# Filler transposes that keep the tensor engine busy: more places in the slot schedule, and a new choice of accumulator-bank half and wait

A Trainium2 kernel in raw Bass, reviewed for correctness before it was run.

## The reference

~~~python
import numpy as np
import jax
import jax.numpy as jnp
def _softmax(x, axis=-1):
    return jax.nn.softmax(x, axis=axis)
def _gelu(x):
    return jax.nn.gelu(x, approximate=True)
def _silu(x):
    return jax.nn.silu(x)
def _sigmoid(x):
    return jax.nn.sigmoid(x)
def _layernorm(x, axis=-1, eps=1e-05):
    m = jnp.mean(x, axis=axis, keepdims=True)
    v = jnp.var(x, axis=axis, keepdims=True)
    return (x - m) / jnp.sqrt(v + eps)
def _scatter_add(tgt, idx, src, axis=0):
    return tgt.at[idx].add(src)
def _segment_sum(src, seg, n):
    return jax.ops.segment_sum(src, seg, n)
kernel_name = 'mk_xattn_ffn_d1_seqx_r4_8b3185'
def setup_inputs(seed: int=0):
    np.random.seed(seed)
    _w = jnp.asarray
    def _rec_inputs():
        import jax
        import jax.numpy as jnp
        _rk = jax.random.key(seed)
        x = 7.22e-05 + 1 * jax.random.normal(jax.random.fold_in(_rk, 1), (4, 512, 512), jnp.float32)
        _lenS = 512 - jax.random.randint(jax.random.fold_in(_rk, 7), (4,), 0, max(1, 512 // 4) + 1, jnp.int32)
        _lenS2 = 512 - jax.random.randint(jax.random.fold_in(_rk, 8), (4,), 0, max(1, 512 // 4) + 1, jnp.int32)
        _ctx_512P = jax.random.normal(jax.random.fold_in(_rk, 11), (4, 16, 128), jnp.float32)
        _ctx_512c = jax.random.dirichlet(jax.random.fold_in(_rk, 511), 0.3 * jnp.ones((16,), jnp.float32), (4, 512))
        _ctx_512t = jnp.einsum('bsk,bkd->bsd', _ctx_512c, _ctx_512P)
        _ctx_512t = _ctx_512t * jax.lax.rsqrt(jnp.mean(jnp.square(_ctx_512t)) + 1e-12) * 0.953939
        ctx_512 = -0.000514642 + 1.00011 * (_ctx_512t + 0.3 * jax.random.normal(jax.random.fold_in(_rk, 611), (4, 512, 128), jnp.float32))
        return (x, ctx_512)
    x, ctx_512 = _rec_inputs()
    def _L0_xattn_setup():
        import jax, jax.numpy as jnp
        import numpy as np
        N_HEADS = 16
        N_KV_HEADS = 4
        ROPE_THETA = 10000.0
        EPS = 1e-05
        def _rms_norm(x, w):
            var = jnp.mean(x * x, axis=-1, keepdims=True)
            return x * jax.lax.rsqrt(var + EPS) * w
        def _rope_sin_cos(T, head_dim, dtype):
            inv_freq = 1.0 / ROPE_THETA ** (jnp.arange(0, head_dim, 2, dtype=jnp.float32) / head_dim)
            t = jnp.arange(T, dtype=jnp.float32)
            freqs = jnp.outer(t, inv_freq)
            emb = jnp.concatenate([freqs, freqs], -1)
            return (jnp.sin(emb).astype(dtype)[None, None], jnp.cos(emb).astype(dtype)[None, None])
        def _rotate_half(x):
            h = x.shape[-1] // 2
            x1, x2 = (x[..., :h], x[..., h:])
            return jnp.concatenate([-x2, x1], axis=-1)
        key = jax.random.key(seed)
        ks = jax.random.split(key, 6)
        B, T, C = (2, 512, 512)
        Ckv = C // N_HEADS * N_KV_HEADS
        return {'q': jax.random.normal(ks[0], (B, T, C), jnp.float32), 'k': jax.random.normal(ks[1], (B, T, Ckv), jnp.float32), 'v': jax.random.normal(ks[2], (B, T, Ckv), jnp.float32), 'q_norm_w': jnp.ones((C,), jnp.float32), 'k_norm_w': jnp.ones((Ckv,), jnp.float32), 'w_out': jax.random.normal(ks[3], (C, C), jnp.float32) * C ** (-0.5)}
    _L0_xattn_all = _L0_xattn_setup()
    _L0_xattn_in = {k: v for k, v in _L0_xattn_all.items() if k in ('q_norm_w', 'k_norm_w', 'w_out')}
    del _L0_xattn_all
    def _L0_ffn_setup():
        import jax, jax.numpy as jnp
        import numpy as np
        H = 512
        I = 256
        K = 8
        E = 128
        TOPK = 4
        EPS = 1e-08
        key = jax.random.key(seed)
        ks = jax.random.split(key, 10)
        s = 0.02
        return {'x': jax.random.normal(ks[0], (4, 512, H), jnp.float32), 'w_router': jax.random.normal(ks[1], (H, E), jnp.float32) * s, 'w_gate': jax.random.normal(ks[2], (H, K * I), jnp.float32) * s, 'w_up': jax.random.normal(ks[3], (H, K * I), jnp.float32) * s, 'w_down': jax.random.normal(ks[4], (I, H), jnp.float32) * s, 'amplitudes': jax.random.normal(ks[5], (E, K, 2), jnp.float32) * 0.1, 'expert_scale': jnp.ones((E,), jnp.float32), 'shared_w_gate': jax.random.normal(ks[6], (H, 2 * I), jnp.float32) * s, 'shared_w_up': jax.random.normal(ks[7], (H, 2 * I), jnp.float32) * s, 'shared_w_down': jax.random.normal(ks[8], (2 * I, H), jnp.float32) * s}
    _L0_ffn_all = _L0_ffn_setup()
    _L0_ffn_in = {k: v for k, v in _L0_ffn_all.items() if k in ('w_router', 'w_gate', 'w_up', 'w_down', 'amplitudes', 'expert_scale', 'shared_w_gate', 'shared_w_up', 'shared_w_down')}
    del _L0_ffn_all
    return {'x': x, 'ctx_512': ctx_512, 'L0_xattn_q_norm_w': _L0_xattn_in['q_norm_w'], 'L0_xattn_k_norm_w': _L0_xattn_in['k_norm_w'], 'L0_xattn_w_out': _L0_xattn_in['w_out'], 'L0_ffn_w_router': _L0_ffn_in['w_router'], 'L0_ffn_w_gate': _L0_ffn_in['w_gate'], 'L0_ffn_w_up': _L0_ffn_in['w_up'], 'L0_ffn_w_down': _L0_ffn_in['w_down'], 'L0_ffn_amplitudes': _L0_ffn_in['amplitudes'], 'L0_ffn_expert_scale': _L0_ffn_in['expert_scale'], 'L0_ffn_shared_w_gate': _L0_ffn_in['shared_w_gate'], 'L0_ffn_shared_w_up': _L0_ffn_in['shared_w_up'], 'L0_ffn_shared_w_down': _L0_ffn_in['shared_w_down']}
def reference(x, ctx_512, L0_xattn_q_norm_w, L0_xattn_k_norm_w, L0_xattn_w_out, L0_ffn_w_router, L0_ffn_w_gate, L0_ffn_w_up, L0_ffn_w_down, L0_ffn_amplitudes, L0_ffn_expert_scale, L0_ffn_shared_w_gate, L0_ffn_shared_w_up, L0_ffn_shared_w_down):
    import jax
    import jax.numpy as jnp
    def _L0_xattn_ref(q, k, v, q_norm_w, k_norm_w, w_out):
        import jax, jax.numpy as jnp
        import numpy as np
        N_HEADS = 16
        N_KV_HEADS = 4
        ROPE_THETA = 10000.0
        EPS = 1e-05
        def _rms_norm(x, w):
            var = jnp.mean(x * x, axis=-1, keepdims=True)
            return x * jax.lax.rsqrt(var + EPS) * w
        def _rope_sin_cos(T, head_dim, dtype):
            inv_freq = 1.0 / ROPE_THETA ** (jnp.arange(0, head_dim, 2, dtype=jnp.float32) / head_dim)
            t = jnp.arange(T, dtype=jnp.float32)
            freqs = jnp.outer(t, inv_freq)
            emb = jnp.concatenate([freqs, freqs], -1)
            return (jnp.sin(emb).astype(dtype)[None, None], jnp.cos(emb).astype(dtype)[None, None])
        def _rotate_half(x):
            h = x.shape[-1] // 2
            x1, x2 = (x[..., :h], x[..., h:])
            return jnp.concatenate([-x2, x1], axis=-1)
        B, T, C = q.shape
        hd = C // N_HEADS
        g = N_HEADS // N_KV_HEADS
        q = _rms_norm(q, q_norm_w)
        k = _rms_norm(k, k_norm_w)
        q = q.reshape(B, T, N_HEADS, hd).transpose(0, 2, 1, 3)
        k = k.reshape(B, T, N_KV_HEADS, hd).transpose(0, 2, 1, 3)
        v = v.reshape(B, T, N_KV_HEADS, hd).transpose(0, 2, 1, 3)
        sin, cos = _rope_sin_cos(T, hd, q.dtype)
        q = q * cos + _rotate_half(q) * sin
        k = k * cos + _rotate_half(k) * sin
        qg = q.reshape(B, N_KV_HEADS, g, T, hd)
        scale = 1.0 / jnp.sqrt(jnp.asarray(hd, q.dtype))
        scores = jnp.einsum('bgnqd,bgkd->bgnqk', qg, k) * scale
        causal = jnp.tril(jnp.ones((T, T), bool))
        scores = jnp.where(causal, scores, jnp.asarray(-1e+30, scores.dtype))
        attn = jax.nn.softmax(scores, axis=-1)
        out = jnp.einsum('bgnqk,bgkd->bgnqd', attn, v)
        out = out.reshape(B, N_HEADS, T, hd).transpose(0, 2, 1, 3).reshape(B, T, C)
        return out @ w_out.T
    def _L0_ffn_ref(x, w_router, w_gate, w_up, w_down, amplitudes, expert_scale, shared_w_gate, shared_w_up, shared_w_down):
        import jax, jax.numpy as jnp
        import numpy as np
        H = 512
        I = 256
        K = 8
        E = 128
        TOPK = 4
        EPS = 1e-08
        B, S, _ = x.shape
        T = B * S
        xt = x.reshape(T, H)
        probs = jax.nn.softmax(xt @ w_router, axis=-1)
        topk_p, topk_idx = jax.lax.top_k(probs, TOPK)
        topk_w = topk_p / (jnp.sum(topk_p, axis=-1, keepdims=True) + EPS)
        gate = (xt @ w_gate).reshape(T, K, I)
        up = (xt @ w_up).reshape(T, K, I)
        basis = jax.nn.silu(gate) * up
        p = amplitudes[..., 0] ** 2 + amplitudes[..., 1] ** 2
        mix = p / (jnp.sum(p, axis=-1, keepdims=True) + EPS)
        mix_sel = mix[topk_idx]
        mixed = jnp.einsum('tek,tki->tei', mix_sel, basis)
        down = jnp.einsum('tei,ih->teh', mixed, w_down)
        coeff = topk_w * expert_scale[topk_idx]
        out = jnp.einsum('teh,te->th', down, coeff)
        shared = jax.nn.silu(xt @ shared_w_gate) * (xt @ shared_w_up) @ shared_w_down
        out = out + shared
        return out.reshape(B, S, H)
    x = x + _L0_xattn_ref(_layernorm(x, axis=-1), ctx_512, ctx_512, L0_xattn_q_norm_w, L0_xattn_k_norm_w, L0_xattn_w_out)
    x = x + _L0_ffn_ref(_layernorm(x, axis=-1), L0_ffn_w_router, L0_ffn_w_gate, L0_ffn_w_up, L0_ffn_w_down, L0_ffn_amplitudes, L0_ffn_expert_scale, L0_ffn_shared_w_gate, L0_ffn_shared_w_up, L0_ffn_shared_w_down)
    return x
_drawn_inputs = setup_inputs
def setup_inputs(seed=0):
    import zlib
    import numpy as np
    out = dict(_drawn_inputs(seed))
    spreads = {'L0_xattn_q_norm_w': (1.0, 0.2),
     'L0_xattn_k_norm_w': (1.0, 0.2),
     'L0_ffn_expert_scale': (1.0, 0.6)}
    factors = {'L0_ffn_w_router': 8.0,
     'L0_ffn_w_gate': 4.757,
     'L0_ffn_w_up': 4.648,
     'L0_ffn_w_down': 4.638,
     'L0_ffn_amplitudes': 8.0,
     'L0_ffn_shared_w_gate': 3.042,
     'L0_ffn_shared_w_up': 2.96,
     'L0_ffn_shared_w_down': 2.981}
    for name, (base, spread) in spreads.items():
        noise = np.random.default_rng([zlib.crc32(name.encode()), seed]).standard_normal(out[name].shape)
        drawn = base * np.exp(spread * noise) if base else spread * noise
        out[name] = jnp.asarray(drawn.astype(out[name].dtype))
    for name, factor in factors.items():
        out[name] = (out[name] * factor).astype(out[name].dtype)
    return out
~~~

## The kernel before

This version passed the check below.

Parts that the change does not touch are left out, as marked.

~~~python
import math
from contextlib import ExitStack
import concourse.bass as bass
from concourse import mybir
SPAN = ((7, 6), (4, 8), (4, 8), (4, 9))
FIRST, LAST = -40, 248
CORE = dict(split=-1, inverse=0, maxima=0, spread=1, second_pass=3, inverse_turn=5,
            values=(6, 8), high=1)
LEAD = dict(inverse=-1, spread=1, second_pass=4, inverse_turn=5, values=(9, None), high=0)
FIRST_TILES = dict(
    rope=(-34, -32, -20, -12, -7, 6, 8, 14, 19, 24), turn=(-17, -13, -8, -1, 6, 12, 15, 21, 29, 31),
    stack=((), (), (), (), (7, 7, 7, 13), (17, 29), (16, 18, 18, 19), (22,) * 4, (30,) * 4, (35,) * 4))
SECOND_TILES = dict(
    rope=(-21, -17, -13, -9, -5, -2, 0, 7, 12, 17), turn=(-16, -12, -6, -5, -1, 4, 8, 12, 17, 21),
    stack=((-14, -8), (-11, -11, -10, -9), (-5, -4, -3, -2), (1, 1, 2, 3), (5, 5, 6, 6),
           (7, 8), (9, 10, 11, 12), (13, 14, 15, 16), (18, 19, 20, 21), (24, 25, 26, 27)))
LATER_TILES = dict(
    rope=(-26, -19, -15, -12, -8, -5, -1, 7, 12, 17), turn=(-21, -15, -12, -9, -3, 4, 8, 12, 17, 21),
    stack=((-20, -16), (-14, -13, -12, -11), (-8, -7, -6, -5), (0, 1, 2, 3), (5, 5, 6, 6),
           (7, 8), (9, 10, 11, 12), (13, 14, 15, 16), (18, 19, 20, 21), (24, 25, 26, 27)))
THROUGH_DRAM = (5,)
OWN_PLACE = 6
ROPE_DVE = (0, 1, 2)
APART = 3
STACKED_IN_PAIR = (1,)
PREP = dict(key_squares=(-39, 4, -29, -10), key_scale=(-36, 5, -26, -7), query_scale=(-35, 7, -23, -6))
SPLIT, LAST_SPLIT = dict(high=(3, 2), low=(2, 1)), dict(high=(5, 4), low=(4, 3))
MOMENTS = (-39, -38, 4, 5, -33, -27, -13, -9)
CONTEXT, STORED = -46, 0
ROPE3 = (-33, -32, -15, -9)
START = (32, 56, 80, 104, 128, 152, 176, 200, 222)
UNREAD_FIRST = 26, 5, 4, 7
UNREAD_AFTER_TURN = {-17: (5, 4, 5), -13: (6, 5, 5, 4)}
UNREAD = {-5: dict(scores=6), 1: dict(scores=6)}
ROUTER_SPLIT, DOWN_SPLIT = (33, 35), 62
HIGH_DVE, EARLIER_LOW, LATER_RESIDUAL = {1: 36}, {1: (3, 2)}, START[0] + 2
LOADS, XLOAD, SELECT = (-7, 2, -3), 8, 1
PROJECT, LATE, SHARED, DOWN, UNITS = 0, ((2, 6), (4, 7), (6, 9)), 8, 10, 12
TILE_AT = dict(scales=(1, 3), normalize=(2, 4), turn_x=(3, 5), route=(6, 7))
PAIR_AT = dict(choose=8, keep=9, coefficients=9, turn_choice=10, mix=12)
BEFORE_AT = dict(turn_down=(8, 9))
def filler_slots():
    table = {}
    for p, start in enumerate(START):
        for i in range(2):
            if p < len(START) - 1:
                table[start + PROJECT + i] = "project", "wo", 2 * p + i
                table[start + SHARED + i] = "unit", 8, 2 * p + i
                for w in range(6):
                    table[start + UNITS + 2 * w + i] = "unit", w, 2 * p + i
            if p:
                for at, w in LATE:
                    table[start + at + i] = "unit", w, 2 * p - 2 + i
                table[start + DOWN + i] = "down", "ws", 2 * p - 2 + i
    return table
def attention_and_mixture_kernel(nc, x, ctx_in, q_norm_w, k_norm_w, w_out, w_router, w_units, w_down,
                                 shared_w_down, amplitudes, expert_scale, rope, out):
    F32, F32R, BF16 = mybir.dt.float32, mybir.dt.float32r, mybir.dt.bfloat16
    ALU, ACT, AX = mybir.AluOpType, mybir.ActivationFunctionType, mybir.AxisListType
    P = 128
    B, T, C = x.shape
    KVW = ctx_in.shape[2]
    D = rope.shape[3]
    HALF = D // 2
    KV = KVW // D
    G = C // D // KV
    TT = T // P
    NT = B * TT
    KC = C // P
    NC = B * KV
    NH = NC * G
    NE = w_router.shape[2]
    NW = w_units.shape[0]
    I = w_units.shape[3] // 2
    NK = amplitudes.shape[1]
    NS = NW - NK
    KD, KS = w_down.shape[1], shared_w_down.shape[1]
    ND = KD + KS
    DW = ND // 2 * P
    PARTS = (0, 1), (2, 3)
    TOPK = 4
    EPS = 1e-5
    EPS_FFN = 1e-8
    SCALE = 1.0 / math.sqrt(D)
    FAR = 1e30
    MAXROW = 3 * D
    ROWS = MAXROW + 2
    H = 2
    TH = TT // H
    Q = T // H
    NU = NC * H
    QR, KR, SR, AR, PR, XR, WR = 3, 6, 3, 4, 4, 3, 3
    NB = KV + 1
    W8, W9 = NK, NK + 1
    U0 = 3
    POOL_LOW = (3,)
    f32 = lambda ap: ap.bitcast(F32)
    heads = lambda ap: ap.rearrange("p t (h d) -> p t h d", d=D)
    def xt(g):
        return g % (XR * TT)
    common = ExitStack()
    with common:
        def sb(name, shape, dt=F32):
            return common.enter_context(nc.sbuf_tensor(name, shape, dt))
        x1 = sb("x1", [P, XR * TT, C])
        ct = sb("ct", [P, 2, TT, KVW])
        rope_t = sb("rope_t", [P, 2, TT, D])
        csq = sb("csq", [P, 2, 2, 2, TH, D])
        rw_b, r2_b = sb("rw_b", [P, TH, P]), sb("r2_b", [P, TH, P])
# ... lines 110 to 115 left out
        q_st, k_st = sb("q_st", [ROWS, QR, G, Q], F32R), sb("k_st", [ROWS, KR, T], F32R)
        pr, scores = sb("pr", [P, PR, G * Q]), sb("scores", [P, AR, T])
        mx, sums, rinv = (sb(n, [P, 2, TH, G]) for n in ("mx", "sums", "rinv"))
        mhl, m_t = sb("mhl", [P, 2, TH, 2 * G], F32R), sb("m_t", [2 * G, Q], F32R)
        rrep, r_t = sb("rrep", [P, TH, P]), sb("r_t", [P, 2, Q])
        o_h = sb("o_h", [P, KV, T], F32R)
        mask_qk = sb("mask_qk", [P, T])
        ident = sb("ident", [P, P])
        w_h, wd_h = sb("w_h", [P, WR, KC, 2 * I], F32R), sb("wd_h", [P, KD, C], F32R)
        t_h, t_l = sb("t_h", [P, KC, T], F32R), sb("t_l", [P, KC, T], F32R)
        xn = sb("xn", [P, C])
        with ExitStack() as before:
            early = before.enter_context(nc.sbuf_tensor("early", [P, 2, G, TH * (TH + 1) // 2 * P], F32))
        macc, hs8, hs9 = sb("macc", [P, TT, I]), sb("hs8", [P, 2, I]), sb("hs9", [P, 2, I])
        th, gb = sb("th", [P, 2, I]), sb("gb", [P, 2, I])
        with ExitStack() as before:
            r3 = before.enter_context(nc.sbuf_tensor("r3", [P, 2, TH * G, 3, D], F32))
            rw_v, r2_v = (before.enter_context(nc.sbuf_tensor(n, [P, TH, P], F32)) for n in ("rw_v", "r2_v"))
# ... lines 134 to 142 left out
        def in_place(names, dt):
            with ExitStack() as stack:
                shapes = [P, WR, KC, 2 * I], [P, KD, C], [P, KC, 2 * NE], [P, KV, T]
                return [stack.enter_context(nc.sbuf_tensor(n, shape, dt)) for n, shape in zip(names, shapes)]
        w_l, wd_l, rt_w, o_l = in_place(("w_l", "wd_l", "rt_w", "o_l"), F32R)
        w_raw, wd_raw, rt_raw, att = in_place(("w_raw", "wd_raw", "rt_raw", "att"), F32)
        def bank(name, banks=1):
            return common.enter_context(nc.psum_tensor(name, [P, 512 * banks], F32))
        pair = bank("pair", 2)
        s_bank = [bank(f"s{i}") for i in range(SR)]
        o_bank = bank("o_bank")
        u_bank = [bank("u0"), bank("u1")]
        turned_copy = nc.dram_tensor("turned_copy", [H * NB, 2, D, G, Q], F32).ap()
        def sem(name):
            return common.enter_context(nc.semaphore(name))
# ... lines 158 to 185 left out
        s_pb, s_ex, s_sel, s_pv = (sem(n) for n in ("pass_b", "exp", "exp_masked", "value_product"))
        s_att, s_oh, s_ol = sem("attended"), sem("out_high"), sem("out_low")
        s_proj, s_x1 = sem("projected"), sem("residual")
        s_ampq, s_mixs = sem("amp_step"), sem("mix_table")
# ... lines 190 to 234 left out
        def maxima_in(s, first):
            u = of_later_span(s, "maxima")
            return u if u is not None and (u < H * KV) == first else None
        def of_span(s, name):
# ... lines 239 to 305 left out
        def splits(s, name):
            def ahead_of(i):
                if name == "low" and i in EARLIER_LOW:
                    return EARLIER_LOW[i]
                return (SPLIT if i < len(chunks) - 1 else LAST_SPLIT)[name]
            return [(i, k) for i, at in enumerate(chunk_slot) for ks, ahead in zip(((0, 1), (2, 3)), ahead_of(i))
                    if s == at - ahead for k in ks]
# ... lines 313 to 401 left out
        def weights_split(i, k):
            if k in POOL_LOW:
                return s_wlp, i * len(POOL_LOW) + sum(j in POOL_LOW for j in range(k + 1))
            return s_wl, i * (KC - len(POOL_LOW)) + sum(j not in POOL_LOW for j in range(k + 1))
        def high_made(i, k):
            if i in HIGH_DVE:
# ... lines 408 to 425 left out
        def short_products(s):
            found = []
            if (u := of_span(s, "inverse_turn")) is not None:
                found.append(("inverse", u))
            if (g := mixture(s, "route")) is not None:
                found.append(("route", g))
            found += [("scores", u * G * TH + m) for u, m in first_pass_tiles(s)[:1] if not apart(u * G * TH + m)]
            if (u := maxima_in(s, first=True)) is not None:
                found.append(("maxima", u - KV))
            for n in tiles_in(s, "turn"):
                if n > U0:
                    found.append(("turn", n))
            found += [("scores", u * G * TH + m) for u, m in first_pass_tiles(s)[1:] if not apart(u * G * TH + m)]
            if (u := maxima_in(s, first=False)) is not None:
                found.append(("maxima", u - KV))
            if (p := routing(s, "turn_choice")) is not None:
                found.append(("choice", p))
# ... lines 443 to 450 left out
        short_no = {f: i for i, f in enumerate(shorts)}
        short_read = dict(maxima=s_mout, turn=s_tl, inverse=s_rout, scores=s_max, x=s_txl, route=s_lg,
                          choice=s_cfo, mix=s_wt, down=s_dl)
        def short(kind, i):
# ... lines 455 to 465 left out
        def scores_bank(i):
            return u_bank[i // APART % 2] if apart(i) else short("scores", i)
        def scores_free(i):
            if not apart(i):
                return short_free("scores", i)
            return (s_max, i - 2 * APART + 1) if apart(i - 2 * APART) else stacks_read[False]
        def masked_scores(u, m):
            h, j, t, i = span(u)[1], m // TH, m % TH, u * G * TH + m
            if u < KV:
                return early[:, u % 2, j, t * (t + 1) // 2 * P:(t + 1) * (t + 2) // 2 * P]
            return scores[:, i % AR, 0:(h * TH + t + 1) * P]
        def load_chunk(e, i):
            p, w = chunks[i]
# ... lines 479 to 484 left out
        def sync_engine(e):
# ... lines 486 to 553 left out
            for s in slots:
                for n in tiles_in(s - STORED, "turn"):
                    if through_dram(n):
                        store_turned(n)
                for i in range(WR, len(chunks)):
                    if s == chunk_slot[i - WR] + 2:
                        load_chunk(e, i)
# ... lines 561 to 573 left out
                if s == LOADS[2]:
                    first_weights()
                if (u := of_later_span(s, "maxima")) is not None:
                    rows(u)
                if s - 1 in fillers and fillers[s - 1][0] == "down":
# ... lines 579 to 588 left out
        def pool_engine(e):
            e.memset(half_neg[:], -0.5).then_inc(s_small, 1)
            e.memset(ident[:], 0.0)
            e.memset(lg[:, :, :, NE:NE + 8], -1.0)
            e.memset(top4[:], -1.0).then_inc(s_sent, 1)
            e.memset(mask_qk[:], 0.0).then_inc(s_zero, 1)
            e.wait_ge(s_zero, 1)
            e.affine_select(out=ident[:], in_=ident[:], compare_op=ALU.not_equal, fill=1.0, base=0,
                            pattern=[[-1, P]], channel_multiplier=1)
            tri = mask_qk[:, T - P:T]
# ... lines 599 to 750 left out
        def scalar_engine(e):
# ... lines 752 to 760 left out
            def turned_high(n):
                e.wait_ge(s_turn, n + 1)
                for m in [m for m in range(U0 + 1, n) if m % 2 == n % 2 and OWN_PLACE not in (m, n)][-1:]:
                    for s, v in turned_read(m):
                        e.wait_ge(s, v)
                e.activation(turned(n)[0], short("turn", n)[:, 0:Q], ACT.Copy).then_inc(s_th, 1)
            def stacked_high(n):
                for i, (turned, done) in enumerate(((s_turn_a, s_th_a), (s_turn, s_th))):
# ... lines 769 to 771 left out
            def maxima_out(u):
                e.wait_ge(s_mt, u - KV + 1)
                if u > KV:
                    e.wait_ge(*max_rows(u - 1))
                e.activation(m_t[:], short("maxima", u - KV)[0:2 * G, 0:Q], ACT.Copy).then_inc(s_mout, 1)
            def row_sum(u, m):
                h, j, t, i = span(u)[1], m // TH, m % TH, u * G * TH + m
# ... lines 779 to 784 left out
            def inverse_out(u):
                e.wait_ge(s_rt1, u + 1)
                if u >= 2:
                    e.wait_ge(s_att, u - 1)
                e.activation(r_t[:, u % 2, :], short("inverse", u)[:, 0:Q], ACT.Copy).then_inc(s_rout, 1)
            def exponential(u, k):
                n = step_no(u, k)
# ... lines 792 to 799 left out
            def out_high(u):
                b, h, kv = span(u)
                e.wait_ge(s_att, u + 1)
                e.activation(o_h[:, kv, h * Q:(h + 1) * Q], att[:, kv, h * Q:(h + 1) * Q], ACT.Copy).then_inc(s_oh, 1)
            def normalize(n):
# ... lines 805 to 818 left out
            def logits_low(g):
                e.wait_ge(s_route, g + 1)
                if g >= 4:
                    e.wait_ge(s_prob, g // 2 - 1)
                e.activation(ex[:, g // 2 % 2, g % 2, :], short("route", g)[:, NE:2 * NE], ACT.Copy).then_inc(s_lgl, 1)
            def router_exp(p):
                r = p % 2
# ... lines 826 to 848 left out
            e.wait_ge(s_mask, 1)
            e.activation(k_st[MAXROW:ROWS, :, :], ident[MAXROW:ROWS, 0:1].unsqueeze(2).broadcast_to([ROWS - MAXROW, KR, T]),
                         ACT.Identity, scale=0.0, bias=1.0).then_inc(s_ones, 1)
            def high(n):
# ... lines 853 to 856 left out
            for s in slots:
                if (u := maxima_in(s, first=True)) is not None:
                    maxima_out(u)
                for u in attended_before(s):
                    out_high(u)
                for n in tiles_in(s, "turn"):
                    high(n)
                if (u := of_span(s, "inverse_turn")) is not None:
                    inverse_out(u)
                if s - 1 in fillers and fillers[s - 1][0] == "unit":
                    tanh(fillers[s - 1])
                if (g := mixture(s, "route")) is not None:
                    logits_low(g)
                if (g := mixture(s, "normalize")) is not None:
# ... lines 871 to 896 left out
        def vector_engine(e):
# ... lines 898 to 982 left out
            def turned_low(n):
                e.wait_ge(s_th, n + 1)
                high, low = turned(n)
                e.tensor_tensor(low, short("turn", n)[:, 0:Q], f32(high), ALU.subtract
                                ).then_inc(s_tl, 1)
            def stacked_low(n):
# ... lines 989 to 1007 left out
            def maxima_split(u):
# ... lines 1009 to 1015 left out
                e.scalar_tensor_tensor(lo, mx[:, r], -1.0, f32(hi), ALU.mult, ALU.subtract).then_inc(s_mlo, 1)
            def inverse(u):
                e.wait_ge(s_sum, (u + 1) * G * TH)
                if u >= 2:
                    e.wait_ge(s_rrep, u - 1)
                e.reciprocal(rinv[:, u % 2], sums[:, u % 2]).then_inc(s_rinv, 1)
            def attended(u):
# ... lines 1023 to 1026 left out
                if hb >= H:
                    e.wait_ge(s_proj, (hb - H + 1) * TH)
                e.tensor_tensor(att[:, kv, h * Q:(h + 1) * Q], o_bank[:, u % 2 * Q:(u % 2 + 1) * Q],
                                r_t[:, u % 2, :], ALU.mult).then_inc(s_att, 1)
            def residual(f):
                n = f[2]
# ... lines 1033 to 1072 left out
            def logits(g):
                p, r = g // 2, g // 2 % 2
                e.wait_ge(s_lgl, g + 1)
                if p >= 2 and g % 2 == 0:
                    e.wait_ge(s_coef, p - 1)
                e.tensor_tensor(lg[:, r, g % 2, 0:NE], short("route", g)[:, 0:NE], ex[:, r, g % 2, :], ALU.add).then_inc(s_lg, 1)
                if g % 2:
                    e.wait_ge(s_lg, g + 1)
# ... lines 1081 to 1152 left out
                e.wait_ge(s_ga, n + 1)
                e.scalar_tensor_tensor(to, th[:, n % 2, :], scale, gate_v, ALU.mult, ALU.mult).then_inc(s_gb, 1)
            def down_low(g, k):
                e.wait_ge(s_dh, 2 * g + k + 1)
                e.tensor_tensor(d_l[:, g % 2, k * DW:(k + 1) * DW], short("down", 2 * g + k)[:, 0:DW],
                                f32(d_h[:, g % 2, k * DW:(k + 1) * DW]), ALU.subtract).then_inc(s_dl, 1)
            def finish(f):
                g = f[2]
                xs = x1[:, xt(g), :]
                e.wait_ge(s_down, g + 1)
                e.tensor_tensor(xs, xs, u_bank[filler_no[f] % 2][:], ALU.add).then_inc(s_done, 1)
            def low(n):
                if n <= U0:
                    stacked_low(n)
                else:
                    turned_low(n)
            evict = dict(unit=gate, project=residual, down=finish)
            for s in slots:
                for u, m in first_pass_tiles(s)[:1]:
                    row_max(u, m)
                for n in tiles_in(s, "turn"):
                    low(n)
                for i, at in HIGH_DVE.items():
                    if s == at:
                        for k in range(KC):
                            weights_high(i, k)
                if s - 1 in fillers and s != LATER_RESIDUAL:
                    evict[fillers[s - 1][0]](fillers[s - 1])
                if s == DOWN_SPLIT:
                    for k in range(KD):
                        down_weights_low(k)
                if s == START[0]:
                    mixture_table()
                for u, m in first_pass_tiles(s)[1:]:
                    row_max(u, m)
                if s == LATER_RESIDUAL:
                    residual(fillers[s - 1])
                if (p := routing(s, "keep")) is not None:
                    keep_largest(p)
                if (p := routing(s, "choose")) is not None:
                    choose(p)
                if (hb := of_half(s, "key_squares")) is not None:
                    key_squares(hb)
                if (p := routing(s, "mix")) is not None:
                    token_weights(p)
                if (u := of_later_span(s, "split")) is not None:
                    maxima_split(u)
                for n in tiles_in(s, "rope"):
                    if rope_on_dve(n):
                        rope(n)
                for n in range(U0 + 1):
                    if s == ROPE3[n]:
                        rope_stacked(n)
                if s == ROUTER_SPLIT[1]:
                    router_low()
                if (g := mixture(s, "turn_x")) is not None:
                    x_low(g)
                if (g := mixture(s, "route")) is not None:
                    logits(g)
                if (g := turned_down(s)) is not None:
                    for k in range(2):
                        down_low(g, k)
                if (p := routing(s, "coefficients")) is not None:
                    coefficients(p)
                for u in value_block(s):
                    attended(u)
                for g in moments_in(s):
                    moments(g)
                if (u := of_span(s, "inverse")) is not None:
                    inverse(u)
                for i, k in splits(s, "low"):
                    if k not in POOL_LOW:
                        weights_low(i, k)
        def tensor_engine(e):
            p_free = [stacks_read[True]] if STACKED_IN_PAIR else [(s_mask, 1)]
            value_spans_begun = [0]
            def unread(count):
                if value_spans_begun[0]:
                    e.wait_ge(s_att, value_spans_begun[0])
                for _ in range(count):
                    e.transpose(o_bank[:, 0:P], ident[:], ident[:])
            def unread_in(s, place):
                if count := UNREAD.get(s, {}).get(place, 0):
                    unread(count)
            def turn_in(n):
                e.wait_ge(*roped(n))
                e.wait_ge(s_mask, 1)
                e.wait_ge(*short_free("turn", n))
                bank = short("turn", n)
                for t in range(TH):
                    last = e.transpose(bank[:, t * P:(t + 1) * P], r1_b[:, n % 2, t, :], ident[:])
                last.then_inc(s_turn, 1)
            def turn_stacked(n):
                e.wait_ge(*roped(n))
                e.wait_ge(s_mask, 1)
                for i, done in enumerate((s_turn_a, s_turn)):
                    e.wait_ge(*stack_free(n, i))
                    for j in range(2):
                        for t in range(TH):
                            copies = r3[:, n % 2, t * G + 2 * i + j].rearrange("p c d -> p (c d)")
                            last = e.transpose(stack_banks(n)[i][0:MAXROW, j * Q + t * P:j * Q + (t + 1) * P], copies, ident[:])
                    last.then_inc(done, 1)
            def maxima_turn(u):
                e.wait_ge(s_mlo, u - KV + 1)
                e.wait_ge(*short_free("maxima", u - KV))
                bank = short("maxima", u - KV)
                for t in range(TH):
                    last = e.transpose(bank[0:2 * G, t * P:(t + 1) * P], f32(mhl[:, u % 2, t, :]), ident[:])
                last.then_inc(s_mt, 1)
            def inverse_turn(u):
                e.wait_ge(s_rrep, u + 1)
                e.wait_ge(*short_free("inverse", u))
                bank = short("inverse", u)
                for t in range(TH):
                    last = e.transpose(bank[:, t * P:(t + 1) * P], rrep[:, t, :], ident[:])
                last.then_inc(s_rt1, 1)
            def pass_a(u, m):
                b, h, kv = span(u)
                j, t, i = m // TH, m % TH, u * G * TH + m
                w = max((h * TH + t + 1) * P, 2 * P)
                for s, v in keys_in(u):
                    e.wait_ge(s, v)
                e.wait_ge(*queries_in(u, j))
                e.wait_ge(*scores_free(i))
                e.matmul(scores_bank(i)[:, 0:w], q_st[0:MAXROW, u % QR, j, t * P:(t + 1) * P],
                         k_st[0:MAXROW, (b * KV + kv) % KR, 0:w], start=True, stop=True).then_inc(s_pa, 1)
            def turn_probabilities(u, k):
                e.wait_ge(s_sum, (u + 1) * G * TH)
                e.wait_ge(*p_free[0])
                w = Q - seen(u, k)
                for j in range(G):
                    for t in range(k, TH):
                        at = j * w + t * P - seen(u, k)
                        last = e.transpose(pair[:, at:at + P], masked_scores(u, j * TH + t)[:, k * P:(k + 1) * P], ident[:])
                last.then_inc(s_pb, 1)
                p_free[0] = (s_ex, step_no(u, k) + 1)
            def pass_b(u, k):
                b, h, kv = span(u)
                e.wait_ge(*max_rows(u))
                e.wait_ge(s_ones, 1)
                e.wait_ge(*p_free[0])
                w = Q - seen(u, k)
                n = T // w
                for i in range(G // n):
                    dst = pair[:, i * T:(i + 1) * T].rearrange("p (j n) -> p j n", j=n)
                    last = e.matmul(dst, k_st[:, (b * KV + kv) % KR, k * P:(k + 1) * P],
                                    q_st[:, u % QR, i * n:(i + 1) * n, Q - w:Q], start=True, stop=True)
                last.then_inc(s_pb, 1)
                p_free[0] = (s_ex, step_no(u, k) + 1)
            def value_products(spans):
                for u in spans:
                    b, h, kv = span(u)
                    if u >= 2:
                        e.wait_ge(s_att, u - 1)
                    for k in range(steps(u)):
                        n, w = step_no(u, k), Q - seen(u, k)
                        end = (u % 2 + 1) * Q
                        e.wait_ge(*probable(u, k))
                        for j in range(G):
                            last = e.matmul(o_bank[j * D:(j + 1) * D, end - w:end], ct[:, b % 2, k, kv * D:(kv + 1) * D],
                                            pr[:, n % PR, j * w:(j + 1) * w], start=(k == 0), stop=(k == steps(u) - 1))
                last.then_inc(s_pv, sum(steps(u) for u in spans))
            def turn_x(n):
                e.wait_ge(s_xn, n + 1)
                e.wait_ge(*short_free("x", n))
                bank = short("x", n)
                for k in range(KC):
                    last = e.transpose(bank[:, k * P:(k + 1) * P], xn[:, k * P:(k + 1) * P], ident[:])
                last.then_inc(s_xt, 1)
            def route(n):
                cols = slice(n % TT * P, (n % TT + 1) * P)
                e.wait_ge(s_txl, n + 1)
                e.wait_ge(s_rtl, 1)
                e.wait_ge(*short_free("route", n))
                bank = short("route", n)
                for k in range(KC):
                    for m, t in enumerate((t_h, t_l)):
# ... lines 1330 to 1332 left out
            def turn_choice(p):
# ... lines 1334 to 1336 left out
                for t in range(2):
                    last = e.transpose(bank[:, t * P:(t + 1) * P], cf[:, t, 0:NE], ident[:])
                last.then_inc(s_cft, 1)
            def mix(p):
# ... lines 1341 to 1347 left out
            def turn_down(g):
# ... lines 1349 to 1354 left out
                for h in range(2):
                    e.wait_ge(*short_free("down", 2 * g + h))
                    bank = short("down", 2 * g + h)
                    for k in range(ND // 2):
                        last = e.transpose(bank[:, k * P:(k + 1) * P], blocks[h * (ND // 2) + k], ident[:])
                    last.then_inc(s_dt, 1)
            def project(f, part):
# ... lines 1362 to 1390 left out
                if part == 1:
                    last.then_inc(s_unit, 1)
            def down(f, part):
                g = f[2]
                i, n = chunk_no[g // 2, "ws"], filler_no[f]
                if part == 0:
                    e.wait_ge(s_dl, 2 * g + 2)
                    e.wait_ge(s_wdl, KD)
                    e.wait_ge(*evicted(order[n - 2]))
                for k in range(part * ND // 2, (part + 1) * ND // 2):
                    if k < KD:
                        wh, wl = wd_h[:, k, :], wd_l[:, k, :]
                    else:
                        if g % 2 == 0:
                            e.wait_ge(*weights_split(i, k - KD))
                        wh, wl = w_h[:, i % WR, k - KD, :], w_l[:, i % WR, k - KD, :]
                    rows = slice(k * P, (k + 1) * P)
                    for m, (dd, ww) in enumerate(((d_h, wh), (d_h, wl), (d_l, wh))):
                        last = e.matmul(u_bank[n % 2][:], dd[:, g % 2, rows], ww, start=(k == 0 and m == 0),
                                        stop=(k == ND - 1 and m == 2))
                if part == 1:
                    last.then_inc(s_down, 1)
            def turn(n):
                if n <= U0:
                    turn_stacked(n)
                else:
                    turn_in(n)
            def probabilities(u, k):
                if u < KV:
                    turn_probabilities(u, k)
                else:
                    pass_b(u, k)
            product = dict(unit=unit, project=project, down=down)
            e.wait_ge(s_mask, 1)
            unread(UNREAD_FIRST[0])
            e.wait_ge(s_agg, TH)
            unread(UNREAD_FIRST[1])
            e.wait_ge(s_ktab_v, 1)
            unread(UNREAD_FIRST[2])
            e.wait_ge(s_rs_v, 1)
            unread(UNREAD_FIRST[3])
            for s in slots:
                unread_in(s, "inverse")
                if (u := of_span(s, "inverse_turn")) is not None:
                    inverse_turn(u)
                unread_in(s, "route")
                if (g := mixture(s, "route")) is not None:
                    route(g)
                unread_in(s, "scores")
                for u, m in first_pass_tiles(s)[:1]:
                    pass_a(u, m)
                unread_in(s, "maxima")
                if (u := maxima_in(s, first=True)) is not None:
                    maxima_turn(u)
                unread_in(s, "turn")
                for n in tiles_in(s, "turn"):
                    turn(n)
                if s == FIRST_TILES["turn"][0]:
                    unread(UNREAD_AFTER_TURN[s][0])
                    e.wait_ge(s_rc_v, 2)
                    unread(UNREAD_AFTER_TURN[s][1])
                    e.wait_ge(s_rs_v, 2)
                    unread(UNREAD_AFTER_TURN[s][2])
                if s == FIRST_TILES["turn"][1]:
                    unread(UNREAD_AFTER_TURN[s][0])
                    e.wait_ge(s_rs_v, 3)
                    unread(UNREAD_AFTER_TURN[s][1])
                    e.wait_ge(s_tl_a, 1)
                    unread(UNREAD_AFTER_TURN[s][2])
                    e.wait_ge(s_tl, 1)
                    unread(UNREAD_AFTER_TURN[s][3])
                if s in fillers:
                    product[fillers[s][0]](fillers[s], 0)
                if (spans := value_block(s)):
                    value_products(spans)
                    value_spans_begun[0] = spans[-1] + 1
                for u, m in first_pass_tiles(s)[1:]:
                    pass_a(u, m)
                if (u := maxima_in(s, first=False)) is not None:
                    maxima_turn(u)
                if (p := routing(s, "turn_choice")) is not None:
                    turn_choice(p)
                if (g := mixture(s, "turn_x")) is not None:
                    turn_x(g)
                if (p := routing(s, "mix")) is not None:
                    mix(p)
                unread_in(s, "probabilities")
                if (step := second_pass_step(s)) is not None:
                    probabilities(*step)
                if (g := turned_down(s)) is not None:
                    turn_down(g)
                if s in fillers:
                    product[fillers[s][0]](fillers[s], 1)
        with nc.Block() as block:
            @block.sync
            def _(e):
                sync_engine(e)
            @block.gpsimd
            def _(e):
                pool_engine(e)
            @block.scalar
            def _(e):
                scalar_engine(e)
            @block.vector
            def _(e):
                vector_engine(e)
            @block.tensor
            def _(e):
                tensor_engine(e)
def _rope_tables(length, width):
    import numpy as np
    exponent = np.arange(0, width, 2, dtype=np.float32) / np.float32(width)
    inv_freq = (np.float32(1.0) / np.power(np.float32(10000.0), exponent)).astype(np.float32)
    freqs = np.outer(np.arange(length, dtype=np.float32), inv_freq).astype(np.float32)
    cos, sin = np.cos(freqs), np.sin(freqs)
    return np.stack([np.concatenate([cos, cos], -1), np.concatenate([-sin, sin], -1)]).astype(np.float32)
def _layout(inputs):
    import numpy as np
    def rows(a):
        return a.reshape(-1, 128, a.shape[1]).transpose(1, 0, 2)
    take = lambda name: np.asarray(inputs[name])
    amplitudes = take("L0_ffn_amplitudes")
    k = amplitudes.shape[1]
    gate, up = take("L0_ffn_w_gate"), take("L0_ffn_w_up")
    width = gate.shape[1] // k
    gate = np.concatenate([gate, take("L0_ffn_shared_w_gate")], 1)
    up = np.concatenate([up, take("L0_ffn_shared_w_up")], 1)
    units = np.stack([rows(np.concatenate([gate[:, w:w + width], up[:, w:w + width]], 1))
                      for w in range(0, gate.shape[1], width)])
    rope = _rope_tables(512, 32).reshape(2, -1, 128, 32).transpose(2, 0, 1, 3)
    named = [("x", take("x")), ("ctx", take("ctx_512")), ("q_norm_w", take("L0_xattn_q_norm_w")),
             ("k_norm_w", take("L0_xattn_k_norm_w")), ("w_out_t", rows(take("L0_xattn_w_out").T)),
             ("w_router", rows(take("L0_ffn_w_router"))), ("w_units", units),
             ("w_down", rows(take("L0_ffn_w_down"))), ("shared_w_down", rows(take("L0_ffn_shared_w_down"))),
             ("amplitudes", amplitudes), ("expert_scale", take("L0_ffn_expert_scale")),
             ("rope", rope)]
    return [(name, np.ascontiguousarray(a)) for name, a in named]
def kernel(**inputs):
    import concourse.bacc as bacc
    from concourse.bass_utils import run_bass_kernel_spmd
    nc = bacc.Bacc("TRN2", target_bir_lowering=False, num_devices=1, dynamic_dma_scratch_size=1024)
    arrays, args = {}, []
    for name, a in _layout(inputs):
        arrays[f"in_{name}"] = a
        args.append(nc.dram_tensor(f"in_{name}", a.shape, mybir.dt.from_np(a.dtype),
                                   kind="ExternalInput").ap())
    shape = arrays["in_x"].shape
    args.append(nc.dram_tensor("out", shape, mybir.dt.float32, kind="ExternalOutput").ap())
    attention_and_mixture_kernel(nc, *args)
    r = run_bass_kernel_spmd(nc, [arrays], core_ids=[0])
    return r.results[0]["out"]
~~~

## The change

The version fills more of TensorE's idle gaps in the first forty-odd slots with identity transposes whose results nobody reads, so that the array's clock stays up. To avoid stalling on the newest value product, the transposes now go to the half of `o_bank` that the newest span did not use. They wait only until the span before it has been consumed. `valued` records which spans have had their value products issued, and its length selects both the half and the wait.

~~~diff
--- before.py
+++ after.py
@@ -30,9 +30,12 @@
 ROPE3 = (-33, -32, -15, -9)
 START = (32, 56, 80, 104, 128, 152, 176, 200, 222)
 UNREAD_FIRST = 26, 5, 4, 7
 UNREAD_AFTER_TURN = {-17: (5, 4, 5), -13: (6, 5, 5, 4)}
-UNREAD = {-5: dict(scores=6), 1: dict(scores=6)}
+UNREAD = {-5: dict(scores=12), 1: dict(scores=13), 5: dict(probabilities=10), 12: dict(probabilities=9),
+          15: dict(scores=2, turn=5), 19: dict(inverse=3, scores=4, probabilities=4), 21: dict(scores=8),
+          22: dict(scores=5), 24: dict(scores=2), 26: dict(probabilities=8), 28: dict(maxima=8), 32: dict(scores=6),
+          36: dict(scores=5, turn=4), 38: dict(route=4, probabilities=4), 39: dict(route=6), 40: dict(maxima=7)}
 ROUTER_SPLIT, DOWN_SPLIT = (33, 35), 62
 HIGH_DVE, EARLIER_LOW, LATER_RESIDUAL = {1: 36}, {1: (3, 2)}, START[0] + 2
 LOADS, XLOAD, SELECT = (-7, 2, -3), 8, 1
 PROJECT, LATE, SHARED, DOWN, UNITS = 0, ((2, 6), (4, 7), (6, 9)), 8, 10, 12
@@ -1224,14 +1227,15 @@
                     if k not in POOL_LOW:
                         weights_low(i, k)
         def tensor_engine(e):
             p_free = [stacks_read[True]] if STACKED_IN_PAIR else [(s_mask, 1)]
-            value_spans_begun = [0]
+            valued = []
             def unread(count):
-                if value_spans_begun[0]:
-                    e.wait_ge(s_att, value_spans_begun[0])
+                half = len(valued) % 2
+                if len(valued) > 1:
+                    e.wait_ge(s_att, len(valued) - 1)
                 for _ in range(count):
-                    e.transpose(o_bank[:, 0:P], ident[:], ident[:])
+                    e.transpose(o_bank[:, half * Q:half * Q + P], ident[:], ident[:])
             def unread_in(s, place):
                 if count := UNREAD.get(s, {}).get(place, 0):
                     unread(count)
             def turn_in(n):
@@ -1462,9 +1466,9 @@
                 if s in fillers:
                     product[fillers[s][0]](fillers[s], 0)
                 if (spans := value_block(s)):
                     value_products(spans)
-                    value_spans_begun[0] = spans[-1] + 1
+                    valued.extend(spans)
                 for u, m in first_pass_tiles(s)[1:]:
                     pass_a(u, m)
                 if (u := maxima_in(s, first=False)) is not None:
                     maxima_turn(u)
~~~

## The check

The check is the build for the chip, then a run in the instruction-level simulator with its race detector on. The run must end, and the outputs must be finite and agree with the reference within bounds. The ways it can end:

A. it passes
B. a data race: two accesses to the same memory (SBUF, PSUM or DRAM) that nothing orders, a PSUM bank conflict among them
C. a semaphore race: a wait that different increments can meet, or an increment or clear that is not ordered with a wait and can change what the wait sees
D. deadlock or hang: instructions wait on each other for ever, whether the build finds the cycle, the simulator stops, or the run times out
E. NaN or inf turns up in an output or on the way
F. wrong values: finite, but they differ from the reference by more than the check allows
G. a read of memory that was never written or still holds another tile's data, or an access out of bounds
H. the build refuses the kernel: no space, an operand or instruction that the hardware rules do not allow, or a check of the builder such as low-precision accumulation
I. the chip stops the program with an error

## The review, before the run

**Slots.** `SPAN` places spans 0 to 7 at slots 0, 7, 14, 21, 28, 34, 40 and 46. With `values=(9, None)` for the lead spans and `(6, 8)` after them, value products fall in slots 9, 16, 23, 30, 36, 42 and so on. This is inferred, because the schedule helpers are left out. It fits `START`: half 0 is projected at 32 after slot 30, half 1 at 56 after slot 54, and half 7 at 200 after slot 199.

**Bytes in `o_bank`.** With n spans valued, the fillers write columns `half * Q` to `half * Q + P`, where half is n % 2. The last user of that half is span n-2. The wait `s_att >= n-1` covers `attended(n-2)`. Span n-1 sits in the other half and is not overwritten. For n = 0 or 1 the chosen half has no earlier reader. `value_products(n)` rewrites the half later in TensorE program order. By address this is safe.

**Written-bits.** A transpose clears the bits of the whole bank on the quadrants it writes but leaves the other data. Each span's accumulation over k is complete inside one `value_products` call, and no filler runs inside it. The next span begins with `start=(k == 0)`. The kernel already reads data whose bits a later transpose cleared, as in the two transposes of `turn_in`. Safe.

**Bank ownership of `o_bank`.** This is the doubtful place. `o_bank` is one bank of 512 fp32, so both halves lie in the same bank and all four quadrants. VectorE reads it in `attended(u)`. The old code waited on `value_spans_begun[0]`, so every begun span had been read before a filler wrote. The new wait leaves the newest span's read free to run.

- Slot 23: TensorE issues `value_products([2])`, so `len(valued)` is 3. VectorE's `attended(2)` waits for this product.
- Slot 24: `dict(scores=2)` runs before `pass_a`. It waits `s_att >= 2`, which covers spans 0 and 1 only, and writes half 1 while `attended(2)` may be reading half 0.
- Between the two, TensorE can only issue the remaining `pass_a` tiles of slot 23. Their waits on `s_max` concern maxima of earlier tiles, which VectorE runs before `attended(2)`. No wait reaches past it.
- Slot 32 (value at 30) and slot 38 (value at 36) look much the same. Slot 12, after the value product at 9, has no wait on `s_att` at all.

The Trainium skill's PSUM page says to guard PSUM by bank and quadrant, not by address. It says a TensorE write beside a VectorE read at disjoint columns of one bank still collides.

**Does the earlier version excuse this?** `value_products` also waits only `s_att >= u - 1`. However, consecutive value blocks are at least four slots apart. In between, TensorE waits on later VectorE work: the three-bank `short` ring, and `evicted(order[n - 2])` for fillers. Those order `attended(u-1)` before the next product. The other visible PSUM uses hand over whole banks, even for shorts of 256 columns. The pass of the old version is therefore no evidence that sharing the bank is accepted.

**Deadlock.** `attended(n-2)` needs its `inverse_turn`, at start+5, and its value product. Both precede the filler in TensorE order. The fillers stop at slot 40, before `turn_down` (64 and later), whose `down_low` precedes `attended` on VectorE. Safe.

**Semaphores.** `s_att` is raised only by VectorE, by one per span, in span order. `len(valued)` equals the old `spans[-1] + 1` when spans are issued in order. Safe.

**Shapes and initialisation.** The largest column is 256 + 128 = 384, below 512. `ident` is ready after `s_mask`. Every place name in `UNREAD` has an `unread_in` call. Numerics are unchanged because nothing reads the filler results.

**Least trust:** the filler at slot 24 against `attended(2)`. The remaining uncertainty is whether the race detector compares PSUM by bank or only by bytes.

A 0.41, B 0.52, C 0.01, D 0.02, E 0.005, F 0.015, G 0.01, H 0.005, I 0.005

Forecast: B

## The result

The version failed with a data race.

~~~text
PsumBankConflict: PSUM bank conflict (core 0): DVE READ(o_bank) and the earlier PE WRITE(o_bank) both use PSUM bank 5, partitions 0-31, and nothing orders them: the earlier instruction is PE instruction #250 and engine DVE is only synchronized with PE instructions through #237. Two engines may not access one 2048-byte PSUM bank within the same 32-partition quadrant at the same time, reads included and whether or not their bytes overlap (here partitions 0-127 on PE and 0-127 on DVE): the bank is one single-ported RAM per partition and the hardware does not arbitrate. On trn2 the NEFF runs to completion and NRT reports TRAINIUM_NC_ERROR_TYPE_PSUM_COLLISION (NRT_EXEC_COMPLETED_WITH_ERR, code 1004), a colliding read can return corrupted data and a colliding Activation or DVE write is mostly dropped; measured for every pairing of a PE write, an Activation read or write and a DVE read or write in one block, clean across quadrants and across banks. Order the two with a semaphore wait, or put them on different banks. (neuron-cc's scheduler fences such pairs, in a pass concourse does not run; Tile serializes the accesses to each PSUM bank.)
Prior Instruction I-9817 :  PE Matmult out=[dt.float32@o_bank_set:[[512, 128], [1, 128]]] in=[dt.float32@ident_set:[[128, 128], [1, 128]], dt.float32@ident_set:[[128, 128], [1, 128]]] start_tensor_calc=True stop_tensor_calc=True is_transpose=True tile_size=(128, 128) tile_position=(0, 0) 
Current Instruction I-5933 : DVE TensorTensor wait:S[inverse_out]>=2 out=[dt.float32@att_set+512:[[2048, 128], [1, 256]]] in=[dt.float32@o_bank_set+256:[[512, 128], [1, 256]], dt.float32@r_t_set+256:[[512, 128], [1, 256]]] op=AluOpType.mult  update:S[attended]++1
~~~

## The repair

A later version passed the same check. Against the failing version:

~~~diff
--- before.py
+++ after.py
@@ -28,19 +28,19 @@
 MOMENTS = (-39, -38, 4, 5, -33, -27, -13, -9)
 CONTEXT, STORED = -46, 0
 ROPE3 = (-33, -32, -15, -9)
 START = (32, 56, 80, 104, 128, 152, 176, 200, 222)
 UNREAD_FIRST = 26, 5, 4, 7
 UNREAD_AFTER_TURN = {-17: (5, 4, 5), -13: (6, 5, 5, 4)}
 UNREAD = {-5: dict(scores=12), 1: dict(scores=13), 5: dict(probabilities=10), 12: dict(probabilities=9),
           15: dict(scores=2, turn=5), 19: dict(inverse=3, scores=4, probabilities=4), 21: dict(scores=8),
           22: dict(scores=5), 24: dict(scores=2), 26: dict(probabilities=8), 28: dict(maxima=8), 32: dict(scores=6),
-          36: dict(scores=5, turn=4), 38: dict(route=4, probabilities=4), 39: dict(route=6), 40: dict(maxima=7)}
+          36: dict(scores=5, turn=4), 38: dict(probabilities=4), 39: dict(route=6), 40: dict(maxima=7)}
 ROUTER_SPLIT, DOWN_SPLIT = (33, 35), 62
 HIGH_DVE, EARLIER_LOW, LATER_RESIDUAL = {1: 36}, {1: (3, 2)}, START[0] + 2
 LOADS, XLOAD, SELECT = (-7, 2, -3), 8, 1
 PROJECT, LATE, SHARED, DOWN, UNITS = 0, ((2, 6), (4, 7), (6, 9)), 8, 10, 12
 TILE_AT = dict(scales=(1, 3), normalize=(2, 4), turn_x=(3, 5), route=(6, 7))
 PAIR_AT = dict(choose=8, keep=9, coefficients=9, turn_choice=10, mix=12)
 BEFORE_AT = dict(turn_down=(8, 9))
 def filler_slots():
     table = {}
@@ -1222,25 +1222,24 @@
                 for g in moments_in(s):
                     moments(g)
                 if (u := of_span(s, "inverse")) is not None:
                     inverse(u)
                 for i, k in splits(s, "low"):
                     if k not in POOL_LOW:
                         weights_low(i, k)
         def tensor_engine(e):
             p_free = [stacks_read[True]] if STACKED_IN_PAIR else [(s_mask, 1)]
-            valued = []
+            value_spans_begun = [0]
             def unread(count):
-                half = len(valued) % 2
-                if len(valued) > 1:
-                    e.wait_ge(s_att, len(valued) - 1)
+                if value_spans_begun[0]:
+                    e.wait_ge(s_att, value_spans_begun[0])
                 for _ in range(count):
-                    e.transpose(o_bank[:, half * Q:half * Q + P], ident[:], ident[:])
+                    e.transpose(o_bank[:, 0:P], ident[:], ident[:])
             def unread_in(s, place):
                 if count := UNREAD.get(s, {}).get(place, 0):
                     unread(count)
             def turn_in(n):
                 e.wait_ge(*roped(n))
                 e.wait_ge(s_mask, 1)
                 e.wait_ge(*short_free("turn", n))
                 bank = short("turn", n)
                 for t in range(TH):
@@ -1461,19 +1460,19 @@
                     unread(UNREAD_AFTER_TURN[s][1])
                     e.wait_ge(s_tl_a, 1)
                     unread(UNREAD_AFTER_TURN[s][2])
                     e.wait_ge(s_tl, 1)
                     unread(UNREAD_AFTER_TURN[s][3])
                 if s in fillers:
                     product[fillers[s][0]](fillers[s], 0)
                 if (spans := value_block(s)):
                     value_products(spans)
-                    valued.extend(spans)
+                    value_spans_begun[0] = spans[-1] + 1
                 for u, m in first_pass_tiles(s)[1:]:
                     pass_a(u, m)
                 if (u := maxima_in(s, first=False)) is not None:
                     maxima_turn(u)
                 if (p := routing(s, "turn_choice")) is not None:
                     turn_choice(p)
                 if (g := mixture(s, "turn_x")) is not None:
                     turn_x(g)
                 if (p := routing(s, "mix")) is not None:
~~~

## Which parts matter

Each of these was run through the same check:

- only the part of the repair at lines 37 to 37 (from `36: dict(scores=5, turn=4), 38: dict(route=4, probabilities=4), 39: di`) of the failing version: failed with a data race, as before
- the repair without its part at lines 37 to 37 (from `36: dict(scores=5, turn=4), 38: dict(route=4, probabilities=4), 39: di`) of the failing version: passed the check

## Why

**The fault.** The fault is the pair of lines in `unread` that choose the half and the wait: `half = len(valued) % 2` and `e.wait_ge(s_att, len(valued) - 1)`. With n spans valued, the wait covers `attended` up to span n-2. Nothing in `unread` orders the filler against `attended(n-1)`, which reads the other half.

Separate halves do not separate the accesses. `o_bank` is one bank of 512 fp32, and both sides use partitions 0-127. The checker orders PSUM by bank and quadrant.

**The two instructions.**
- The DVE read starts at `o_bank_set+256`, takes 256 columns and multiplies by `r_t_set+256`. That is half 1, so u is odd.
- Its output `att_set+512` is kv = 1, h = 0, since a kv row has 512 columns.
- It waits for `inverse_out` at 2. If that wait is u + 1 (the line is left out), this is `attended(1)`.
- The PE write is a transpose of `ident` into columns 0 to 127 of `o_bank`, so it is a filler with an even `len(valued)`.

**Which filler.**
- A length of 4 or more would wait for `s_att >= 3` or higher. VectorE raises `s_att` once per span, in order, so that filler cannot run before `attended(1)`.
- A length of 0 means a filler ahead of `value_products` for span 0 in TensorE order. The read needs span 1's product, which comes later still. The message puts the write at PE #250 and DVE's knowledge of PE at #237.
- That leaves a length of 2: a filler after span 1's value product.

**The order of events.**
1. TensorE issues `value_products` for span 1.
2. It goes on to a filler whose wait is `s_att >= 1`. `attended(0)` alone meets that.
3. The filler writes half 0.
4. `attended(1)` then reads half 1 of the same bank. By the message, DVE is synchronized with PE instructions only through #237.

The message does not print the slot. On the review's inferred placement, with span 1's product at slot 16, the first filler of that length is `inverse=3` at slot 19. The schedule helpers are left out, so this is not established.

**The repair.** The part in `tensor_engine` brings back `value_spans_begun`. `unread` again waits for `s_att` to reach the number of spans whose products have been issued, so every begun `attended` has finished reading before a filler writes the bank. The next product follows the filler on TensorE, and the next `attended` needs that product. This orders the accesses; it does not merely quiet the checker.

The runs of parts decide it. The repair without its `UNREAD` line passed. The `UNREAD` line alone, which drops `route=4` at slot 38, failed with a data race as before. So dropping that entry is not the cure. The longer table does put fillers after value products, where the wait matters (the earlier table's fillers, at slots -5 and 1, come before the first product on the inferred placement), but the whole of it passes with the old wait.

**Not settled.** The part that cures also returns the write to columns `0:P`, and the wait was not tried separately from the columns. By the bank rule the wait is what matters. Keeping the alternating half with a wait of `len(valued)` should pass too (not run). It is also open whether the fillers after spans 2 and later are unordered as well; only one conflict is printed.

## On a chip

Yes, if the two accesses overlap in time. The Trainium skill's PSUM page reports that a TensorE write against a VectorE read on one bank and quadrant, disjoint columns included, raises `PSUM_COLLISION` with status 1004 on trn2 and that the colliding read mostly returns wrong data, which here would be attention output going into `att`. How often the filler and the read would meet on a chip was not run.

## The review in hindsight

The forecast was right. The deciding step was to look past the addresses: after finding the halves disjoint, the review noted that "both halves lie in the same bank and all four quadrants" and that the new wait "leaves the newest span's read free to run".

The place it named is not the one reported. It put least trust in "the filler at slot 24 against `attended(2)`". By its own count `len(valued)` is 3 there, so that filler writes half 1, while the reported write is to columns 0 to 127, half 0, against `attended(1)`.

The review listed slots 24, 32, 38 and 12 and skipped the fillers after span 1. On its own placement the table entry `19: dict(inverse=3, scores=4, probabilities=4)` has length 2, half 0 and a wait of 1. Applying the same argument to each span in turn would have reached it.

It also left 0.41 on a pass because the detector might compare only bytes.

## What to carry to other kernels

When a change relaxes a wait on the ground that two accesses use different columns, check whether the columns share a PSUM bank and quadrant; if they do, the two engines' accesses still have to be ordered, reads included. Dummy writes whose results nobody reads count as writes. When a wait is loosened by one step, go through every span's pair of writer and pending reader, the first ones included, and find the wait that orders each.
